# Conditioned Mamba block with cluster-routed dense layer over 64 short sequences

A Trainium2 kernel in Tile, and a series of changes to it. Each change is traced through the code, then its result is given.

The kernel runs 32 iterations, one for each of four token tiles and eight head groups. Each iteration projects, convolves along the sequence, scans, and has its gated output added later into the `acc` tile of its token tile. TensorE forms most products in PSUM banks of tag `mm`, and `mm_split` and `dt_mm` take each fp32 operand as high and low F32R halves; ScalarE, VectorE and GpSimd evaluate, copy and split. After the eighth group of a token tile, `outp_end` stores `acc` into the DRAM tiles `x1_d` and `x1p_d`. The closing part is a list `units` of closures: `conv` reads `x1p_d` through `pr` tiles, `c2_xpose` transposes and splits, and `route` scores clusters, before a dense layer and `finish` write `out`. PE and sync instructions keep the order of the code, while tracked dependences and slot releases order the rest.

## The inputs

The reference program's inputs, by name, type and shape:

~~~text
x: float32 [64, 32, 512]
cond_128: float32 [64, 128]
fside_S_0: float32 [32]
L0_cond_W0: float32 [128, 128]
L0_cond_b0: float32 [128]
L0_cond_W1: float32 [128, 128]
L0_cond_b1: float32 [128]
L0_cond_W2: float32 [128, 8]
L0_cond_b2: float32 [8]
L0_cond_weight: float32 [8, 32, 32, 1]
L0_cond_bias_k: float32 [8, 32]
L0_attn_in_proj_w: float32 [10304, 512]
L0_attn_conv_weight: float32 [6144, 4]
L0_attn_conv_bias: float32 [6144]
L0_attn_dt_bias: float32 [64]
L0_attn_A_log: float32 [64]
L0_attn_D: float32 [64]
L0_attn_norm_weight: float32 [4096]
L0_attn_out_proj_w: float32 [512, 4096]
L0_cond2_weight: float32 [32, 8, 9]
L0_cond2_c_weight: float32 [32, 128]
L0_ffn_weight: float32 [512, 512]
L0_ffn_bias: float32 [512]
L0_ffn_centroids: float32 [64, 512]
L0_ffn_assignments: int32 [512]
~~~

## The kernel

This version passes the check below.

~~~python
from contextlib import ExitStack
import concourse.bass as bass
import concourse.tile as tile
from concourse import mybir
from concourse._compat import with_exitstack
F32 = mybir.dt.float32
F32R = mybir.dt.float32r
BF16 = mybir.dt.bfloat16
AF = mybir.ActivationFunctionType
ALU = mybir.AluOpType
AX = mybir.AxisListType
PSUM = bass.MemoryType.PSUM
DRAM = bass.MemoryType.DRAM
P = 128
NB = 64
L = 32
DM = 512
NG = 8
HPG = 8
NT = 4
TOK = 512
NBG = 4
KC = 4
EPS = 1e-05
THRESHOLD = 0.01
INV_TEMPERATURE = 10.0
@with_exitstack
def mamba_block_kernel(
    ctx: ExitStack,
    tc: tile.TileContext,
    x_in, pack1, pack2, wk, win, wdt, wout, tw, wf, bf, cent, asg, cl_in, out,
):
    nc = tc.nc
    const = ctx.enter_context(tc.tile_pool(name="const", bufs=1))
    dram = ctx.enter_context(tc.tile_pool(name="dram", bufs=1, space=DRAM))
    x1_d = [dram.tile([16, L, DM], F32, tag=f"x1_{t}", name=f"x1_{t}") for t in range(NT)]
    x1p_d = [dram.tile([4, P, 4, P], F32, tag=f"x1p_{t}", name=f"x1p_{t}") for t in range(NT)]
    wsp_d = [
        dram.tile([P, 2, KC, P], F32, tag=f"wsp_{n}", name=f"wsp_{n}") for n in range(10 * NG)
    ]
    wos_d = [dram.tile([P, 2, KC, DM], F32, tag=f"wos_{g}", name=f"wos_{g}") for g in range(NG)]
    da_d = [dram.tile([P, 256], F32, tag=f"da_{t}", name=f"da_{t}") for t in range(NT)]
    PACK1 = (("condT", NB), ("w0", P), ("w1", P), ("w2", 8), ("b2", 8), ("b0", 1), ("b1", 1))
    PACK2 = (
        ("ident", P), ("cw", P), ("convw", 192), ("convb", 48), ("dsk", 32), ("nw", 32),
        ("same", L), ("pick", 8), ("bk", L), ("dtb", 1), ("alog", 1), ("fs", 1),
    )
    def packed(ap, fields, name, eng):
        n = sum(f[1] for f in fields)
        t = const.tile([P, n], F32, tag=name, name=name)
        eng.dma_start(out=t, in_=ap)
        r, at = {}, 0
        for k, m in fields:
            r[k] = t[:, at : at + m]
            at += m
        return r
    k1 = packed(pack1, PACK1, "pack1", nc.sync)
    ones = const.tile([P, P], F32, tag="ones", name="ones")
    nc.vector.memset(ones, 1.0)
    warm = const.tile([P, 1], F32, tag="warm", name="warm")
    nc.scalar.activation(warm, ones[:, 0:1], AF.Gelu)
    mhalf = const.tile([P, NBG], F32, tag="mhalf", name="mhalf")
    nc.vector.memset(mhalf, -0.5)
    main = ExitStack()
    sb = main.enter_context(tc.tile_pool(name="sb", bufs=1))
    ps = main.enter_context(tc.tile_pool(name="ps", bufs=1, space=PSUM))
    def bank(name, rows=P, cols=TOK):
        return ps.tile([rows, cols], F32, tag="mm", name=name, bufs=7)
    abd = const.tile([P, NBG, P], F32, tag="abd", name="abd")
    nc.vector.memset(abd, 0.0)
    bbd = const.tile([P, NBG, P], F32, tag="bbd", name="bbd")
    nc.vector.memset(bbd, 0.0)
    wk_s = const.tile([P, L, 8], F32, tag="wk_s", name="wk_s")
    nc.sync.dma_start(out=wk_s, in_=wk)
    acc_of = {}
    def load_acc(T):
        acc = sb.tile([P, NBG, DM], F32, tag="acc", name=f"acc{T}", bufs=2)
        nc.sync.dma_start(
            out=acc,
            in_=x_in[16 * T : 16 * T + 16].rearrange("(g b) s d -> (b s) g d", g=NBG),
        )
        acc_of[T] = acc
    load_acc(0)
    k2 = packed(pack2, PACK2, "pack2", nc.sync)
    ident, same, bk_s = k2["ident"], k2["same"], k2["bk"]
    convw_s = k2["convw"].rearrange("p (c k) -> p c k", k=4)
    convb_s, nw_s = k2["convb"], k2["nw"]
    xw = const.tile([P, NG, 4, 4], F32, tag="xw", name="xw")
    xb = const.tile([P, NG, 4], F32, tag="xb", name="xb")
    xd = const.tile([P, NG, 2], F32, tag="xd", name="xd")
    skip = const.tile([P, NG, 2, L], F32, tag="skip", name="skip")
    dta = const.tile([P, 2], F32, tag="dta", name="dta")
    wdt_s = sb.tile([P, KC, P], F32, tag="raw", name="wdt_s", bufs=4)
    nc.sync.dma_start(out=wdt_s, in_=wdt)
    h1_ps = ps.tile([P, NB], F32, tag="gs", name="h1_ps", bufs=1)
    nc.tensor.matmul(h1_ps, lhsT=k1["w0"], rhs=k1["condT"], start=True, stop=True)
    h1 = const.tile([P, NB], F32, tag="h1", name="h1")
    nc.scalar.activation(h1, h1_ps, AF.Gelu, bias=k1["b0"])
    h2_ps = ps.tile([P, NB], F32, tag="gs", name="h2_ps", bufs=1)
    nc.tensor.matmul(h2_ps, lhsT=k1["w1"], rhs=h1, start=True, stop=True)
    h2 = const.tile([P, NB], F32, tag="h2", name="h2")
    nc.scalar.activation(h2, h2_ps, AF.Gelu, bias=k1["b1"])
    agg_of = {}
    def attend(T):
        h2r = sb.tile([P, 16, L], F32, tag="y", name=f"h2r{T}", bufs=3)
        nc.vector.tensor_copy(
            h2r, h2[:, 16 * T : 16 * T + 16].unsqueeze(2).to_broadcast([P, 16, L])
        )
        lg_ps = bank(f"lg_ps{T}", P, 32).rearrange("p (g k) -> p g k", g=NBG)
        for bg in range(NBG):
            nc.tensor.matmul(
                lg_ps[:, bg, :],
                lhsT=h2r[:, 4 * bg : 4 * bg + 4, :].rearrange("p b i -> p (b i)"),
                rhs=k1["w2"],
                start=True,
                stop=True,
            )
        full = [P, NBG, 8]
        lg = sb.tile(full, F32, tag="lg", name=f"lg{T}", bufs=1)
        nc.vector.tensor_tensor(lg, lg_ps, k1["b2"].unsqueeze(1).to_broadcast(full), ALU.add)
        mx = sb.tile([P, NBG], F32, tag="mx", name=f"mx{T}", bufs=2)
        nc.vector.tensor_reduce(mx, lg, AX.X, ALU.max)
        nc.vector.tensor_tensor(lg, lg, mx.unsqueeze(2).to_broadcast(full), ALU.subtract)
        att = sb.tile(full, F32, tag="att", name=f"att{T}", bufs=1)
        nc.scalar.activation(att, lg, AF.Exp)
        sm = sb.tile([P, NBG], F32, tag="sm", name=f"sm{T}", bufs=2)
        nc.vector.tensor_reduce(sm, att, AX.X, ALU.add)
        nc.vector.reciprocal(sm, sm)
        nc.vector.tensor_tensor(att, att, sm.unsqueeze(2).to_broadcast(full), ALU.mult)
        agg = sb.tile([P, NBG, L], F32, tag="agg", name=f"agg{T}", bufs=1)
        nc.vector.tensor_tensor(lg, att, k2["pick"].unsqueeze(1).to_broadcast(full), ALU.mult)
        asel = sb.tile([P, NBG], F32, tag="asel", name=f"asel{T}", bufs=1)
        nc.vector.tensor_reduce(asel, lg, AX.X, ALU.add)
        tmps = {}
        for bg in (3, 0, 1, 2):
            tmp = sb.tile([P, L, 8], F32, tag="aggt", name=f"aggt{T}_{bg}", bufs=2)
            (nc.gpsimd if bg == 3 else nc.vector).tensor_tensor(
                tmp, wk_s, att[:, bg, :].unsqueeze(1).to_broadcast([P, L, 8]), ALU.mult
            )
            tmps[bg] = tmp
            if bg < 3:
                nc.vector.tensor_reduce(agg[:, bg, :], tmp, AX.X, ALU.add)
        agg_of[T] = nc.vector.tensor_reduce(agg[:, 3, :], tmps[3], AX.X, ALU.add).ins
        for q in range(4):
            r = slice(32 * q, 32 * q + 32)
            nc.scalar.copy(abd[r, :, r], agg[r])
            nc.gpsimd.tensor_tensor(
                bbd[r, :, r],
                asel[r].unsqueeze(2).to_broadcast([32, NBG, L]),
                bk_s[r, :].unsqueeze(1).to_broadcast([32, NBG, L]),
                ALU.mult,
            )
    def mm_split(o, a_hi, a_lo, b_hi, b_lo, n):
        last = 3 * n - 1
        j = 0
        for a, b in ((a_hi, b_hi), (a_lo, b_hi), (a_hi, b_lo)):
            for k in range(n):
                nc.tensor.matmul(o, lhsT=a(k), rhs=b(k), start=j == 0, stop=j == last)
                j += 1
    hid_of, cast_of = {}, {}
    def cond(T):
        acc = acc_of[T]
        hid = sb.tile([P, 2, KC, TOK], F32R, tag="hid", name=f"hid{T}", bufs=2)
        hid_hi, hid_lo = hid[:, 0], hid[:, 1]
        hid_of[T] = (hid_hi, hid_lo)
        for k in range(KC):
            h_ps = bank(f"h_ps{T}_{k}")
            for bg in range(NBG):
                nc.tensor.matmul(
                    h_ps[:, 128 * bg : 128 * bg + 128],
                    lhsT=acc[:, bg, 128 * k : 128 * k + 128],
                    rhs=abd[:, bg, :],
                    start=True,
                    stop=True,
                )
            if k == 0:
                b_ps = bank(f"b_ps{T}")
                nc.tensor.matmul(
                    b_ps, lhsT=ones, rhs=bbd.rearrange("p g t -> p (g t)"), start=True, stop=True
                )
                cb_t = sb.tile([P, TOK], F32, tag="y", name=f"cb{T}", bufs=3)
                nc.scalar.copy(cb_t, b_ps)
            h_sb = sb.tile([P, TOK], F32, tag="y", name=f"h_sb{T}_{k}", bufs=3)
            nc.vector.tensor_tensor(h_sb, h_ps, cb_t, ALU.add)
            cast_of[T] = nc.scalar.copy(hid_hi[:, k, :], h_sb).ins
            nc.vector.tensor_tensor(
                hid_lo[:, k, :], h_sb, hid_hi[:, k, :].bitcast(F32), ALU.subtract
            )
            yield
    ctxT = const.tile([P, NB], F32, tag="ctxT", name="ctxT")
    wdt_hi = const.tile([P, 2, KC, P], F32R, tag="wdt_hi", name="wdt_hi")
    wdt_lo = const.tile([P, 2, KC, P], F32R, tag="wdt_lo", name="wdt_lo")
    e1 = const.tile([P, 1], F32, tag="e1", name="e1")
    e2 = const.tile([P, 1], F32, tag="e2", name="e2")
    def setup_x():
        cwx = k2["convw"][:, 0:128].rearrange("p (g q k) -> p q g k", q=4, k=4)
        cbx = convb_s[:, 0:32].rearrange("p (g q) -> p q g", q=4)
        cdx = k2["dsk"].rearrange("p (g q) -> p q g", q=4)
        for q in range(4):
            r = slice(32 * q, 32 * q + 32)
            for c in range(4):
                a = slice(32 * c, 32 * c + 32)
                nc.gpsimd.tensor_copy(xw[r, :, c, :], cwx[a, q])
                nc.gpsimd.tensor_copy(xb[r, :, c], cbx[a, q])
            for f in range(2):
                nc.gpsimd.tensor_copy(xd[r, :, f], cdx[64 * f : 64 * f + 32, q])
        for f in range(2):
            nc.gpsimd.tensor_tensor(
                skip[:, :, f, :],
                xd[:, :, f].unsqueeze(2).to_broadcast([P, NG, L]),
                same.unsqueeze(1).to_broadcast([P, NG, L]),
                ALU.mult,
            )
    def setup_rest():
        at = sum(w for _, w in PACK2[:-3])
        for q in range(4):
            for hh in range(2):
                for f in range(2):
                    r = 32 * q + 16 * hh + 8 * f
                    nc.sync.dma_start(
                        out=dta[r : r + 8], in_=pack2[2 * q + f : 64 : 8, at : at + 2]
                    )
        wz = sb.tile([P, 2, KC, P], F32, tag="dt", name="wz", bufs=1)
        nc.vector.memset(wz, 0.0)
        wv = wdt_s[:, :, 0:64].rearrange("p k (g q f) -> p f k q g", q=4, f=2)
        for hh in range(2):
            dst = wz[:, hh].rearrange("p k (q h f g) -> p h f k q g", q=4, h=2, f=2)
            for f in range(2):
                nc.vector.tensor_copy(dst[:, hh, f], wv[:, f])
        nc.scalar.copy(wdt_hi, wz)
        nc.vector.tensor_tensor(wdt_lo, wz, wdt_hi.bitcast(F32), ALU.subtract)
        ac = const.tile([P, 2], F32, tag="ac", name="ac")
        nc.vector.tensor_scalar(ac[:, 0:1], dta[:, 1:2], 88.0, None, ALU.min)
        nc.vector.tensor_scalar(ac[:, 1:2], dta[:, 1:2], 88.0, 0.0, ALU.subtract, ALU.max)
        nc.vector.tensor_scalar(ac[:, 1:2], ac[:, 1:2], 80.0, None, ALU.min)
        nc.scalar.activation(e1, ac[:, 0:1], AF.Exp)
        nc.scalar.activation(e2, ac[:, 1:2], AF.Exp)
        ct_ps = ps.tile([P, NB], F32, tag="gs", name="ct_ps", bufs=1)
        nc.tensor.matmul(ct_ps, lhsT=k2["cw"], rhs=k1["condT"], start=True, stop=True)
        nc.vector.tensor_scalar(ctxT, ct_ps, k2["fs"], None, ALU.add)
    dtt_of, m_of = {}, {}
    def dt_mm(T):
        hid_hi, hid_lo = hid_of[T]
        d_ps = bank(f"d_ps{T}")[:, 0:256]
        n = 0
        for a, b in ((wdt_hi, hid_hi), (wdt_lo, hid_hi), (wdt_hi, hid_lo)):
            for hh in range(2):
                for k in range(KC):
                    nc.tensor.matmul(
                        d_ps, lhsT=a[:, hh, k, :], rhs=b[:, k, 256 * hh : 256 * hh + 256],
                        start=n == 0, stop=n == 23,
                    )
                    n += 1
        return d_ps
    def dt_stage(T):
        d_ps = dt_mm(T)
        w = sb.tile([P, 5, 256], F32, tag="dt", name=f"dt{T}", bufs=1)
        v, e, s, q, m = (w[:, n] for n in range(5))
        nc.vector.tensor_scalar(v, d_ps, dta[:, 0:1], None, ALU.add)
        nc.scalar.activation(e, v, AF.Abs)
        nc.scalar.activation(e, e, AF.Exp, scale=-1.0)
        yield
        nc.vector.tensor_scalar(s, e, 2.0, None, ALU.add)
        nc.vector.reciprocal(s, s)
        nc.vector.tensor_tensor(s, s, e, ALU.mult)
        nc.vector.tensor_tensor(e, s, s, ALU.mult)
        yield
        nc.vector.tensor_scalar(q, e, 1.0 / 15.0, None, ALU.mult)
        for c in (13.0, 11.0, 9.0, 7.0, 5.0, 3.0):
            nc.vector.scalar_tensor_tensor(q, q, 1.0 / c, e, ALU.add, ALU.mult)
            if c in (11.0, 5.0):
                yield
        nc.vector.scalar_tensor_tensor(q, q, 1.0, s, ALU.add, ALU.mult)
        nc.vector.tensor_scalar(v, v, 0.0, None, ALU.max)
        yield
        nc.vector.scalar_tensor_tensor(v, q, 2.0, v, ALU.mult, ALU.add)
        nc.vector.tensor_scalar(m, v, e1, 1.0e4, ALU.mult, ALU.min)
        nc.vector.tensor_scalar(m, m, e2, 200.0, ALU.mult, ALU.min)
        nc.scalar.activation(m, m, AF.Exp, scale=-1.0)
        nc.vector.memset(m.rearrange("h (b t) -> h b t", t=L)[:, :, 0:1], 0.0)
        m_of[T] = m
        dtt = sb.tile([P, 8, L], F32, tag="dtt", name=f"dtt{T}", bufs=2)
        nc.vector.transpose(dtt.rearrange("p b j -> p (b j)"), v)
        dtt_of[T] = dtt.rearrange("p b (h g) -> p h b g", h=4)
        yield
    def da_store(T):
        nc.sync.dma_start(out=da_d[T], in_=m_of.pop(T))
    ORDER = [("B", 0), ("C", 0), ("x", 0), ("z", 0), ("x", 1), ("z", 1),
             ("x", 2), ("z", 2), ("x", 3), ("z", 3)]
    def chunk_id(g, kind, c):
        if kind == "z":
            return 4 * g + c
        if kind == "x":
            return 32 + 4 * g + c
        return (64 if kind == "B" else 72) + g
    raws = {}
    splits = {}
    def w_tile(n):
        return sb.tile([P, 2, KC, P], F32R, tag="wsp", name=f"wsp{n}", bufs=7)
    def w_load(n):
        i, c = divmod(n, 10)
        if i >= NT * NG:
            return
        if i >= NG:
            w = w_tile(n)
            nc.sync.dma_start(out=w.bitcast(F32), in_=wsp_d[n % (10 * NG)])
            splits[n] = w
            return
        w = sb.tile([P, KC, P], F32, tag="raw", name=f"w{n}", bufs=4)
        kind, k = ORDER[c]
        if kind == "x":
            for q in range(4):
                nc.sync.dma_start(
                    out=w[:, :, 32 * q : 32 * q + 32],
                    in_=win[32 + 4 * i + q][:, :, 32 * k : 32 * k + 32],
                )
        else:
            nc.sync.dma_start(out=w, in_=win[chunk_id(i, kind, k)])
        raws[n] = w
    ahead = [0]
    def w_ahead(n):
        while ahead[0] <= n + (5 if ahead[0] < 10 * NG else 6):
            w_load(ahead[0])
            ahead[0] += 1
    def w_split(n):
        if n >= NG * 10:
            return
        w = raws.pop(n)
        t = w_tile(n)
        nc.scalar.copy(t[:, 0], w)
        nc.gpsimd.tensor_tensor(t[:, 1], w, t[:, 0].bitcast(F32), ALU.subtract)
        splits[n] = t
    keep = []
    state = {}
    def chunk(i, c):
        n = 10 * i + c
        g = i % NG
        kind, k = ORDER[c]
        st = state[i]
        w_ahead(n)
        with tc.issue_after(cast_of[0]):
            w_split(n + 3)
        for m, t in keep:
            nc.sync.dma_start(out=wsp_d[m], in_=t.bitcast(F32))
        keep.clear()
        w2 = splits.pop(n)
        if i < NG:
            keep.append((n, w2))
        hi, lo = w2[:, 0], w2[:, 1]
        hid_hi, hid_lo = hid_of[i // NG]
        o = bank(f"mm{n}")
        mm_split(
            o,
            lambda q: hi[:, q, :],
            lambda q: lo[:, q, :],
            lambda q: hid_hi[:, q, :],
            lambda q: hid_lo[:, q, :],
            KC,
        )
        tag, bufs = {"B": ("B", 2), "C": ("C", 2), "x": ("x", 4), "z": ("z", 6)}[kind]
        t = sb.tile([P, TOK], F32, tag=tag, name=f"{kind}{n}", bufs=bufs)
        if kind == "z":
            nc.scalar.activation(t, o, AF.Silu)
        else:
            if kind == "x":
                taps, bias = xw[:, g, k, :], xb[:, g, k : k + 1]
            else:
                cc = chunk_id(g, kind, k) - 32
                taps, bias = convw_s[:, cc, :], convb_s[:, cc : cc + 1]
            nc.scalar.activation(t, o, AF.Identity, bias=bias, scale=taps[:, 3:4])
            ov = o.rearrange("p (b t) -> p b t", t=L)
            tv = t.rearrange("p (b t) -> p b t", t=L)
            for d in (1, 2, 3):
                nc.vector.scalar_tensor_tensor(
                    tv[:, :, d:],
                    ov[:, :, : L - d],
                    taps[:, 3 - d : 4 - d],
                    tv[:, :, d:],
                    ALU.mult,
                    ALU.add,
                )
            nc.scalar.activation(t, t, AF.Silu)
        st[(kind, k)] = t
    def flip(i, k):
        st = state[i]
        t = st.pop(("x", k))
        if k == 0:
            st["xs"] = sb.tile([P, 16, 4, L], F32, tag="xs", name=f"xs{i}", bufs=1)
        nc.vector.transpose(st["xs"][:, :, k], t.rearrange("p (n t) -> p n t", t=L))
    def da_load(i):
        T, g = divmod(i, NG)
        da = sb.tile([P, 4, 256], F32, tag="da", name=f"da{i}", bufs=1)
        for q in range(4):
            src = da_d[T][32 * q : 32 * q + 32].rearrange("(h g) x -> g h x", g=NG)[g]
            nc.sync.dma_start(
                out=da[32 * q : 32 * q + 32], in_=src.partition_broadcast(32)
            )
        state[i]["da"] = da
    def scan(i):
        T, g = divmod(i, NG)
        st = state[i]
        src = sb.tile([P, 4, 8, L], F32, tag="src", name=f"src{i}", bufs=1)
        nc.gpsimd.tensor_tensor(
            src,
            dtt_of[T][:, :, :, g].unsqueeze(3).to_broadcast([P, 4, 8, L]),
            same.unsqueeze(1).unsqueeze(1).to_broadcast([P, 4, 8, L]),
            ALU.mult,
        )
        flat = src.rearrange("p h b t -> p (h b t)")
        nc.vector.tensor_tensor_scan(
            flat, st.pop("da").rearrange("p h x -> p (h x)"), flat, 0.0, ALU.mult, ALU.add
        )
        st["dec"] = src
    def gram(i, hh):
        st = state[i]
        if hh == 0:
            st["g_ps"] = ps.tile([P, 16, L], F32, tag="gs", name=f"g_ps{i}", bufs=1)
        b, c = st[("B", 0)], st[("C", 0)]
        for n in range(8 * hh, 8 * hh + 8):
            at = slice(32 * n, 32 * n + 32)
            for q in range(4):
                nc.tensor.matmul(
                    st["g_ps"][32 * q : 32 * q + 32, n, :],
                    lhsT=b[:, at], rhs=c[:, at], start=True, stop=True,
                )
    def decay(i):
        st = state[i]
        dec = st["dec"].rearrange("p (h f) b t -> p h f (b t)", h=2)
        gv = st.pop("g_ps").rearrange("p (h b) t -> p h (b t)", h=2)
        nc.vector.tensor_tensor(
            dec, dec, gv.unsqueeze(2).to_broadcast([P, 2, 2, 256]), ALU.mult
        )
        for f in range(2):
            d = st["dec"].rearrange("p (h f) b t -> p f h b t", h=2)[:, f]
            nc.vector.tensor_tensor(
                d,
                d,
                skip[:, i % NG, f].unsqueeze(1).unsqueeze(1).to_broadcast([P, 2, 8, L]),
                ALU.add,
            )
    def y_part(i, a, e):
        st = state[i]
        if a == 0:
            st["y"] = [bank(f"y{i}_{q}") for q in range(4)]
        for n in range(a, e):
            hh, b = divmod(n, 8)
            for f in range(2):
                for q in range(4):
                    r = slice(32 * q, 32 * q + 32)
                    nc.tensor.matmul(
                        st["y"][q][64 * f : 64 * f + 64, 32 * n : 32 * n + 32],
                        lhsT=st["xs"][r, n, 2 * f : 2 * f + 2].rearrange("p e x -> p (e x)"),
                        rhs=st["dec"][r, 2 * hh + f, b, :],
                        start=True,
                        stop=True,
                    )
    def yend(i, c):
        g = i % NG
        st = state[i]
        cc = 4 * g + c
        y = st["y"][c]
        y2 = sb.tile([P, TOK], F32, tag="y2", name=f"y2{i}_{c}", bufs=3)
        nc.scalar.activation(y2, y, AF.Square)
        z = st.pop(("z", c))
        nc.vector.scalar_tensor_tensor(
            z, y, nw_s[:, cc : cc + 1], z, ALU.mult, ALU.mult
        )
        if c == 0:
            st["y2"] = y2
            st["yhi"] = sb.tile([P, 4, TOK], F32R, tag="yhi", name=f"yhi{i}", bufs=1)
            st["ylo"] = sb.tile([P, 4, TOK], F32R, tag="ylo", name=f"ylo{i}", bufs=1)
        else:
            nc.gpsimd.tensor_tensor(y2, st["y2"], y2, ALU.add)
            st["y2"] = y2
        hi, lo = st["yhi"][:, c, :], st["ylo"][:, c, :]
        nc.scalar.copy(hi, z)
        nc.vector.tensor_tensor(lo, z, hi.bitcast(F32), ALU.subtract)
    def sumsq(i):
        st = state[i]
        ys = st.pop("y2")
        yt = sb.tile([P, 16, L], F32, tag="y2", name=f"yt{i}", bufs=3)
        nc.vector.transpose(yt.rearrange("p b c -> p (b c)"), ys)
        part = sb.tile([P, 16], F32, tag="part", name=f"part{i}", bufs=2)
        nc.vector.tensor_reduce(part, yt, AX.X, ALU.add)
        st["part"] = part
    def sumsq2(i):
        st = state[i]
        part = st.pop("part")
        s_ps = bank(f"s_ps{i}", P, NBG)
        pv = part.rearrange("p (g b) -> p b g", b=4)
        for q in range(4):
            nc.tensor.matmul(
                s_ps[32 * q : 32 * q + 32, :], lhsT=same, rhs=pv[:, q, :], start=True, stop=True
            )
        var = sb.tile([P, NBG], F32, tag="var", name=f"var{i}", bufs=2)
        nc.vector.tensor_scalar(var, s_ps, 1.0 / 512.0, EPS, ALU.mult, ALU.add)
        r = sb.tile([P, NBG], F32, tag="r", name=f"r{i}", bufs=2)
        nc.gpsimd.tensor_tensor(r, var, mhalf, ALU.pow)
        st["r"] = r
    wo_of, wo_new = {}, []
    def wo_load(i):
        T, g = divmod(i, NG)
        t = sb.tile([P, 2, 4, DM], F32R, tag="wo", name=f"wo{i}", bufs=1)
        wo_of[i] = (t[:, 0], t[:, 1])
        if T:
            for h in range(2):
                nc.sync.dma_start(out=t[:, h].bitcast(F32), in_=wos_d[g][:, h])
            return
        for k in range(4):
            w = sb.tile([P, DM], F32, tag="raw", name=f"wor{i}_{k}", bufs=4)
            nc.sync.dma_start(out=w, in_=wout[g, :, k, :])
            nc.scalar.copy(t[:, 0, k, :], w)
            nc.gpsimd.tensor_tensor(t[:, 1, k, :], w, t[:, 0, k, :].bitcast(F32), ALU.subtract)
        wo_new.append((g, t))
    def wo_store():
        for g, t in wo_new:
            nc.sync.dma_start(out=wos_d[g], in_=t.bitcast(F32))
        wo_new.clear()
    def outp(i, bg):
        T, g = divmod(i, NG)
        st = state[i]
        hi, lo = wo_of[i]
        c = slice(128 * bg, 128 * bg + 128)
        o = bank(f"o{i}_{bg}")
        mm_split(
            o,
            lambda k: st["yhi"][:, k, c],
            lambda k: st["ylo"][:, k, c],
            lambda k: hi[:, k, :],
            lambda k: lo[:, k, :],
            4,
        )
        st[("o", bg)] = o
    def outp_end(i, bg):
        T, g = divmod(i, NG)
        st = state[i]
        o = st.pop(("o", bg))
        acc = acc_of[T]
        nc.vector.scalar_tensor_tensor(
            acc[:, bg, :], o, st["r"][:, bg : bg + 1], acc[:, bg, :], ALU.mult, ALU.add
        )
        if g == NG - 1:
            nc.gpsimd.dma_start(
                out=x1_d[T][4 * bg : 4 * bg + 4].rearrange("b s d -> (b s) d"),
                in_=acc[:, bg, :],
            )
            rows = x1p_d[T][bg].rearrange("(s f) b m -> b s f m", f=4)
            for b in range(4):
                (nc.sync if T == NT - 1 else nc.gpsimd).dma_start(
                    out=rows[b],
                    in_=acc[32 * b : 32 * b + 32, bg, :].rearrange("s (f m) -> s f m", f=4),
                )
    w_ahead(-2)
    attend(0)
    w_ahead(-1)
    p_of, c2_of, ffn = {}, {}, {}
    hits = {}
    def p_load(j):
        pr = sb.tile([P, 4, 130], F32, tag="wsp", name=f"pr{j}", bufs=7)
        T, jj = divmod(j, 4)
        nc.vector.memset(pr[:, :, 0:1], 0.0)
        nc.vector.memset(pr[:, :, 129:130], 0.0)
        nc.sync.dma_start(out=pr[:, :, 1:129], in_=x1p_d[T][jj])
        p_of[j] = pr
    tww = const.tile([P, 3, 32], F32, tag="tww", name="tww")
    ctxr = const.tile([P, 16, 4], F32, tag="ctxr", name="ctxr")
    def turned_setup():
        twr = sb.tile([P, 3, P], F32, tag="raw", name="twr", bufs=4)
        rows = tw.rearrange("(f s) d n -> s f (d n)", f=4)
        for f in range(4):
            nc.sync.dma_start(out=twr[f:P:4].rearrange("s d n -> s (d n)"), in_=rows[:, f])
        for q in range(4):
            r = slice(32 * q, 32 * q + 32)
            nc.gpsimd.tensor_copy(
                tww[r].rearrange("p d (f c) -> p d f c", f=4),
                twr[r].rearrange("p d (f o) -> p d f o", f=4)[:, :, :, 8 * q : 8 * q + 8],
            )
        back = sb.tile([P, 4, P], F32, tag="y", name="back", bufs=3)
        turn = sb.tile([P, 4, P], F32, tag="y", name="turn", bufs=3)
        by_o = ident.rearrange("p (f q c) -> p q f c", f=4, q=4)
        by_q = ident.rearrange("p (q f c) -> p q f c", f=4, q=4)
        for r in range(4):
            bo = back[:, r].rearrange("p (f q c) -> p q f c", f=4, q=4)
            bq = turn[:, r].rearrange("p (q f c) -> p q f c", f=4, q=4)
            for q in range(4):
                nc.gpsimd.tensor_copy(bo[:, q], by_q[:, (q + r) % 4])
                nc.gpsimd.tensor_copy(bq[:, (q + r) % 4], by_o[:, q])
        ffn["back"] = back
        ct = ctxT.rearrange("p (t r b) -> p r t b", r=4, b=4)
        cr = ctxr.rearrange("p (t r) b -> p r t b", r=4)
        o = bank("turn_ps")[:, 0:NB].rearrange("p (r t b) -> p r t b", r=4, b=4)
        for r in range(4):
            nc.tensor.matmul(o[:, r], lhsT=turn[:, r], rhs=ct[:, r], start=True, stop=True)
        for r in range(4):
            nc.vector.tensor_copy(cr[:, r], o[:, r])
    def split_load(src, shape, name, tg, bufs):
        raw = sb.tile(shape, F32, tag="raw", name=name + "r", bufs=4)
        nc.sync.dma_start(out=raw, in_=src)
        hi = sb.tile(shape, F32R, tag=tg, name=name + "h", bufs=bufs)
        lo = sb.tile(shape, F32R, tag=tg, name=name + "l", bufs=bufs)
        nc.scalar.copy(hi, raw)
        nc.gpsimd.tensor_tensor(lo, raw, hi.bitcast(F32), ALU.subtract)
        ffn[name] = (hi, lo)
    def ffn_start():
        ffn["next"] = 0
        p_more(5)
        ffn["qsel"] = const.tile([P, 16], F32, tag="qsel", name="qsel")
        ffn["ones"] = const.tile([P, P], BF16, tag="ones_b", name="ones_b")
        nc.vector.memset(ffn["ones"], 1.0)
    def c2_tiles(T):
        if T < 2:
            t = sb.tile([P, 2, 4, TOK], F32R, tag="hid", name=f"c2_{T}", bufs=2)
            return t[:, 0], t[:, 1]
        tags = (("xs", 1), ("acc", 2)) if T == 2 else (("yhi", 1), ("ylo", 1))
        return tuple(
            sb.tile([P, 4, TOK], F32R, tag=tg, name=f"c2_{T}_{tg}", bufs=nb) for tg, nb in tags
        )
    def p_more(n):
        for _ in range(n):
            j = ffn["next"]
            if j < 12:
                p_load(j)
                ffn["next"] = j + 1
    def conv(js):
        src = [p_of.pop(j) for j in js]
        o = [bank(f"cv{j}") for j in js]
        for d in range(3):
            for j, s, t in zip(js, src, o):
                for q in range(4):
                    at = 32 * ((q + j) % 4)
                    rows = slice(32 * q, 32 * q + 32)
                    nc.tensor.matmul(
                        t[at : at + 32].rearrange("p (b m) -> p b m", b=4),
                        lhsT=tww[rows, d, :],
                        rhs=s[rows, :, d : d + 128],
                        start=d == 0,
                        stop=d == 2,
                    )
        for j, t in zip(js, o):
            tg, nb = (("B", 2), ("C", 2), ("x", 4))[2 if j // 4 % 2 else j % 2]
            c2 = sb.tile([P, 4, P], F32, tag=tg, name=f"c2s{j}", bufs=nb)
            nc.vector.tensor_tensor(
                c2,
                t.rearrange("p (b m) -> p b m", b=4),
                ctxr[:, j].unsqueeze(2).to_broadcast([P, 4, P]),
                ALU.add,
            )
            ffn[("c2", j)] = c2
        p_more(len(js))
    def c2_xpose(j):
        T, jj = divmod(j, 4)
        c2 = ffn.pop(("c2", j))
        if jj == 0:
            c2_of[T] = c2_tiles(T)
        o = bank(f"ctp{j}").rearrange("p (b f o) -> p b f o", b=4, f=4)
        for b in range(4):
            nc.tensor.transpose(
                o[:, b].rearrange("p f o -> p (f o)"),
                c2[:, b, :],
                ffn["back"][:, j % 4, :],
            )
        src = o.rearrange("p b f o -> p f b o")
        cols = slice(128 * jj, 128 * jj + 128)
        hi, lo = (t[:, :, cols].rearrange("p f (b o) -> p f b o", o=L) for t in c2_of[T])
        nc.scalar.copy(hi, src)
        nc.vector.tensor_tensor(lo, src, hi.bitcast(F32), ALU.subtract)
    def route(T):
        ct_hi, ct_lo = ffn["ct"]
        c2_hi, c2_lo = c2_of[T]
        o = bank(f"lo{T}", 64)
        mm_split(
            o,
            lambda k: ct_hi[:, k, :],
            lambda k: ct_lo[:, k, :],
            lambda k: c2_hi[:, k, :],
            lambda k: c2_lo[:, k, :],
            4,
        )
        ls = sb.tile([64, TOK], F32, tag="y2", name=f"ls{T}", bufs=3)
        nc.scalar.copy(ls, o)
        ffn[("ls", T)] = ls
    def route2(T):
        ls = ffn.pop(("ls", T))
        t_ps = ps.tile([P, NBG, 64], F32, tag="gs", name=f"lt{T}", bufs=1)
        for bg in range(NBG):
            nc.tensor.transpose(
                t_ps[:, bg, :], ls[:, 128 * bg : 128 * bg + 128], ident[:64, :64]
            )
        full = [P, NBG, 64]
        mx = sb.tile([P, NBG], F32, tag="mx", name=f"rmx{T}", bufs=2)
        nc.vector.tensor_reduce(mx, t_ps, AX.X, ALU.max)
        d = sb.tile(full, F32, tag="aggt", name=f"d{T}", bufs=2)
        nc.vector.tensor_tensor(d, t_ps, mx.unsqueeze(2).to_broadcast(full), ALU.subtract)
        nc.scalar.activation(d, d, AF.Exp, scale=INV_TEMPERATURE)
        sm = sb.tile([P, NBG], F32, tag="sm", name=f"rsm{T}", bufs=2)
        nc.vector.tensor_reduce(sm, d, AX.X, ALU.add)
        nc.vector.reciprocal(sm, sm)
        nc.vector.tensor_tensor(d, d, sm.unsqueeze(2).to_broadcast(full), ALU.mult)
        hit = sb.tile(full, BF16, tag="hit", name=f"hit{T}", bufs=4)
        nc.vector.tensor_scalar(hit, d, THRESHOLD, None, ALU.is_gt)
        nc.vector.tensor_reduce(ffn["qsel"][:, 4 * T : 4 * T + 4], hit, AX.X, ALU.max)
        hits[T] = hit
    def at(f, *a):
        return lambda: f(*a)
    units = [at(conv, (0, 1)), at(conv, (2, 3)), at(conv, (4, 5, 6, 7))]
    units += [at(c2_xpose, j) for j in range(4)]
    units += [at(conv, (8, 9, 10, 11)), at(route, 0)]
    units += [at(c2_xpose, j) for j in range(4, 8)]
    units += [at(route2, 0), at(route, 1)]
    units += [at(c2_xpose, j) for j in range(8, 12)]
    units += [at(route2, 1), at(route, 2), at(conv, (12, 13, 14, 15)), at(route2, 2)]
    units += [at(c2_xpose, j) for j in range(12, 16)]
    def unit(n=1):
        for _ in range(n):
            units.pop(0)()
    NI = NT * NG
    def out_step(i, bg):
        outp(i, bg)
        if bg == 0:
            sumsq2(i)
        outp_end(i, bg)
        if bg == 3:
            state.pop(i)
            wo_of.pop(i)
    order = ExitStack()
    order.enter_context(
        tc.manual_schedule(engines={mybir.EngineType.PE, mybir.EngineType.SP})
    )
    w_split(0)
    with tc.issue_after(agg_of[0]):
        setup_rest()
    for _ in cond(0):
        pass
    dt_steps = dt_stage(0)
    next(dt_steps)
    with tc.issue_after(cast_of[0]):
        w_split(1)
        w_split(2)
    setup_x()
    cond_steps = iter(())
    for i in range(NI):
        j = i - 1
        T, g = divmod(i, NG)
        state[i] = {}
        chunk(i, 0)
        if i and g == 0:
            da_store(T)
        chunk(i, 1)
        if i == 0:
            for _ in dt_steps:
                pass
        if j >= 0:
            y_part(j, 6, 11)
        chunk(i, 2)
        chunk(i, 3)
        if i:
            da_load(i)
        if j >= 0:
            y_part(j, 11, 16)
            yend(j, 0)
        chunk(i, 4)
        flip(i, 0)
        gram(i, 0)
        wo_store()
        if j >= 0:
            yend(j, 1)
        if g == 6 and T + 1 < NT:
            cond_steps = cond(T + 1)
        if g == 7 and T + 1 < NT:
            dt_steps = dt_stage(T + 1)
        chunk(i, 5)
        if i == 0:
            da_store(0)
            da_load(0)
        scan(i)
        if j >= 0:
            yend(j, 2)
        next(cond_steps, None)
        next(dt_steps, None)
        if g == 5 and T + 1 < NT:
            attend(T + 1)
            load_acc(T + 1)
        chunk(i, 6)
        flip(i, 1)
        gram(i, 1)
        if j >= 0:
            yend(j, 3)
            sumsq(j)
        decay(i)
        next(dt_steps, None)
        chunk(i, 7)
        if j >= 0:
            out_step(j, 0)
        next(cond_steps, None)
        next(dt_steps, None)
        chunk(i, 8)
        flip(i, 2)
        if j >= 0:
            out_step(j, 1)
        next(cond_steps, None)
        next(dt_steps, None)
        if i == NI - 3:
            turned_setup()
        if i == NI - 1:
            ffn_start()
        chunk(i, 9)
        flip(i, 3)
        next(dt_steps, None)
        if j >= 0:
            out_step(j, 2)
            out_step(j, 3)
        next(cond_steps, None)
        next(dt_steps, None)
        y_part(i, 0, 6)
        wo_load(i)
    j = NI - 1
    unit(1)
    y_part(j, 6, 11)
    unit(1)
    y_part(j, 11, 16)
    for c in range(4):
        yend(j, c)
    sumsq(j)
    split_load(cent, [P, 4, 64], "ct", "z", 6)
    unit(5)
    unit(2)
    for bg in range(4):
        out_step(j, bg)
    wf_t = sb.tile([P, 2, 4, DM], F32R, tag="wo", name="wf_t", bufs=1)
    wf_hi, wf_lo = wf_t[:, 0], wf_t[:, 1]
    for k in range(4):
        unit(2)
        wr = sb.tile([P, DM], F32, tag="raw", name=f"wfr{k}", bufs=4)
        nc.sync.dma_start(out=wr, in_=wf[:, k, :])
        nc.scalar.copy(wf_hi[:, k, :], wr)
        nc.gpsimd.tensor_tensor(wf_lo[:, k, :], wr, wf_hi[:, k, :].bitcast(F32), ALU.subtract)
    for j in range(12, 16):
        p_load(j)
    asg_i = sb.tile([64, DM], mybir.dt.int32, tag="y2", name="asg_i", bufs=3)
    nc.sync.dma_start(out=asg_i, in_=asg.partition_broadcast(64))
    cl = const.tile([64, 2], F32, tag="cl", name="cl")
    nc.sync.dma_start(out=cl, in_=cl_in)
    asg_f = sb.tile([64, DM], F32, tag="y2", name="asg_f", bufs=3)
    nc.vector.tensor_copy(asg_f, asg_i)
    br = sb.tile([P, 2, DM], F32, tag="da", name="br", bufs=1)
    bias_b, rsel = br[:, 0], br[:, 1]
    nc.sync.dma_start(out=bias_b, in_=bf.partition_broadcast(P))
    unit(len(units))
    oh = sb.tile([64, DM], BF16, tag="B", name="oh", bufs=2)
    nc.vector.tensor_scalar(oh, asg_f, cl[:, 0:1], None, ALU.is_equal)
    oh2 = sb.tile([64, DM], BF16, tag="B", name="oh2", bufs=2)
    nc.vector.tensor_scalar(oh2, asg_f, cl[:, 1:2], None, ALU.is_equal)
    nc.vector.tensor_tensor(oh, oh, oh2, ALU.max)
    fo, x1t = {}, {}
    def x1_load(j):
        T, jj = divmod(j, 4)
        tg, nb = (("raw", 4), ("x", 4))[j % 2]
        x1 = sb.tile([P, DM], F32, tag=tg, name=f"x1s{j}", bufs=nb)
        nc.sync.dma_start(
            out=x1, in_=x1_d[T][4 * jj : 4 * jj + 4].rearrange("b s d -> (b s) d")
        )
        x1t[j] = x1
    def dense(j, lo=0, hi=DM):
        T, jj = divmod(j, 4)
        cols = slice(128 * jj, 128 * jj + 128)
        c2_hi, c2_lo = c2_of[T]
        o = bank(f"fo{j}_{lo}")[:, : hi - lo]
        mm_split(
            o,
            lambda k: c2_hi[:, k, cols],
            lambda k: c2_lo[:, k, cols],
            lambda k: wf_hi[:, k, lo:hi],
            lambda k: wf_lo[:, k, lo:hi],
            4,
        )
        fo[(j, lo)] = o
    for j in range(6):
        x1_load(j)
    dense(0)
    route(3)
    dense(1)
    route2(3)
    dense(2)
    cnt_ps = ps.tile([64, 2], F32, tag="gs", name="cnt_ps", bufs=1)
    for n in range(16):
        nc.tensor.matmul(
            cnt_ps, lhsT=hits[n // 4][:, n % 4, :], rhs=ffn["ones"][:, 0:2],
            start=n == 0, stop=n == 15,
        )
    csel = const.tile([64, 1], F32, tag="csel", name="csel")
    nc.vector.tensor_scalar(csel, cnt_ps[:, 0:1], 0.5, None, ALU.is_gt)
    crep = const.tile([64, P], BF16, tag="crep", name="crep")
    nc.vector.tensor_scalar(crep, ffn["ones"][:64, :], csel, None, ALU.mult)
    dense(3)
    r_ps = ps.tile([P, DM], F32, tag="gs", name="r_ps", bufs=1)
    nc.tensor.matmul(r_ps, lhsT=crep, rhs=oh, start=True, stop=True)
    nc.scalar.copy(rsel, r_ps)
    bm = sb.tile([P, DM], F32, tag="dt", name="bm", bufs=1)
    nc.vector.tensor_tensor(bm, bias_b, rsel, ALU.mult)
    def finish(j, lo=0, hi=DM):
        q = ffn["qsel"][:, j : j + 1]
        o = fo.pop((j, lo))
        x1 = x1t[j]
        nc.vector.scalar_tensor_tensor(
            x1[:, lo:hi], bm[:, lo:hi], q, x1[:, lo:hi], ALU.mult, ALU.add
        )
        d = sb.tile([P, hi - lo], F32, tag="y", name=f"fd{j}_{lo}", bufs=3)
        nc.vector.scalar_tensor_tensor(d, o, q, rsel[:, lo:hi], ALU.mult, ALU.mult)
        nc.vector.tensor_tensor(d, d, x1[:, lo:hi], ALU.add)
        nc.sync.dma_start(
            out=out[4 * j : 4 * j + 4].rearrange("b s d -> (b s) d")[:, lo:hi], in_=d
        )
    for j in range(4, 16):
        if j + 2 < 16:
            x1_load(j + 2)
        finish(j - 4)
        if j < 15:
            dense(j)
    dense(15, 0, 256)
    for j in range(12, 15):
        finish(j)
    dense(15, 256, 512)
    finish(15, 0, 256)
    finish(15, 256, 512)
    order.close()
    main.close()
_INS = ["x_in", "pack1", "pack2", "wk", "win", "wdt", "wout", "tw", "wf", "bf", "cent", "asg", "cl_in"]
def _layout(inputs):
    import numpy as np
    g = {k: np.asarray(v) for k, v in inputs.items()}
    def dperm(a, axis):
        a = np.moveaxis(a, axis, -1)
        s = a.shape
        a = a.reshape(s[:-1] + (128, 4)).swapaxes(-1, -2).reshape(s)
        return np.moveaxis(a, -1, axis)
    def col(v):
        return v.reshape(-1, 1)
    r = {}
    r["x_in"] = dperm(g["x"], 2)
    r["wk"] = np.tile(g["L0_cond_weight"][..., 0].transpose(2, 1, 0), (4, 1, 1))
    bk = np.zeros((32, 32), np.float32)
    bk[:8] = g["L0_cond_bias_k"]
    g1 = [
        g["cond_128"].T, g["L0_cond_W0"], g["L0_cond_W1"], g["L0_cond_W2"],
        np.tile(g["L0_cond_b2"], (128, 1)), col(g["L0_cond_b0"]), col(g["L0_cond_b1"]),
    ]
    r["pack1"] = np.concatenate(g1, axis=1)
    g2 = [
        np.eye(128, dtype=np.float32),
        np.tile(g["L0_cond2_c_weight"].T, (1, 4)),
        g["L0_attn_conv_weight"].reshape(48, 128, 4).transpose(1, 0, 2).reshape(128, 192),
        g["L0_attn_conv_bias"].reshape(48, 128).T,
        np.repeat(g["L0_attn_D"], 64).reshape(32, 128).T,
        g["L0_attn_norm_weight"].reshape(32, 128).T,
        np.tile(np.eye(32, dtype=np.float32), (4, 1)),
        np.tile(np.eye(32, 8, dtype=np.float32), (4, 1)),
        np.tile(bk, (4, 1)),
        col(np.tile(g["L0_attn_dt_bias"], 2)),
        col(np.tile(g["L0_attn_A_log"], 2)),
        col(np.tile(g["fside_S_0"], 4)),
    ]
    r["pack2"] = np.concatenate(g2, axis=1)
    w = dperm(g["L0_attn_in_proj_w"], 1)
    r["win"] = w[:10240].reshape(80, 128, 4, 128).transpose(0, 3, 2, 1)
    r["wdt"] = np.tile(w[10240:].reshape(64, 4, 128).transpose(2, 1, 0), (1, 1, 2))
    r["wout"] = dperm(g["L0_attn_out_proj_w"], 0).T.reshape(8, 4, 128, 512).transpose(0, 2, 1, 3)
    cw9 = g["L0_cond2_weight"]
    tw = np.zeros((4, 32, 3, 4, 32), np.float32)
    for f in range(4):
        for d in range(3):
            for f2 in range(4):
                k = 4 + 4 * (d - 1) + f - f2
                if 0 <= k < 9:
                    for q in range(4):
                        s = slice(8 * q, 8 * q + 8)
                        tw[f, s, d, f2, s] = cw9[s, :, k].T
    r["tw"] = tw.reshape(128, 3, 128)
    wf = dperm(dperm(g["L0_ffn_weight"], 0), 1)
    r["wf"] = wf.T.reshape(4, 128, 512).transpose(1, 0, 2)
    r["bf"] = dperm(g["L0_ffn_bias"], 0)
    r["cent"] = dperm(g["L0_ffn_centroids"], 1).T.reshape(4, 128, 64).transpose(1, 0, 2)
    r["asg"] = dperm(g["L0_ffn_assignments"], 0)
    c = np.arange(64, dtype=np.float32)
    r["cl_in"] = np.stack([c, np.arange(-64, 0).astype(np.float32)], axis=1)
    return {k: np.ascontiguousarray(v) for k, v in r.items()}
def kernel(**inputs):
    import numpy as _np
    import concourse.bacc as _bacc
    import concourse.tile as _tile
    from concourse import mybir as _mybir
    from concourse.bass_utils import run_bass_kernel_spmd as _run
    nc = _bacc.Bacc("TRN2", target_bir_lowering=False, num_devices=1)
    arrays, args = {}, []
    laid = _layout(inputs)
    for name in _INS:
        a = laid[name]
        arrays[f"in_{name}_dram"] = a
        args.append(
            nc.dram_tensor(f"in_{name}_dram", a.shape, _mybir.dt.from_np(a.dtype), kind="ExternalInput").ap()
        )
    args.append(
        nc.dram_tensor("out_0_dram", (64, 32, 512), _mybir.dt.from_np(_np.dtype("float32")), kind="ExternalOutput").ap()
    )
    with _tile.TileContext(nc) as tc:
        mamba_block_kernel(tc, *args)
    r = _run(nc, [arrays], core_ids=[0])
    o = r.results[0]["out_0_dram"].reshape(64, 32, 4, 128)
    return _np.ascontiguousarray(o.transpose(0, 1, 3, 2)).reshape(64, 32, 512)
~~~

## The check

Each version is built for the chip and then run in the instruction-level simulator with its race detector on. The run must end, and the outputs must be finite and agree with the reference within bounds. A version can fail by a data race (a PSUM bank conflict among them), a semaphore race, a deadlock, NaN or inf, wrong values, a read of memory that it has not written, or a refusal by the build. The simulator fills memory that was never written with NaN and refuses most reads of bytes that still belong to an earlier tile. Tile gives a tile its slot at its first write; tiles of one tag take their slots in the order in which the code first writes them, while other ready work may be reordered; a deadlock over slots is found when the kernel is built.

## Change 1, to the kernel above

This one passes the check and is taken as given; a later change starts from it.

~~~diff
--- before.py
+++ after.py
@@ -607,6 +607,13 @@
         ffn["qsel"] = const.tile([P, 16], F32, tag="qsel", name="qsel")
         ffn["ones"] = const.tile([P, P], BF16, tag="ones_b", name="ones_b")
         nc.vector.memset(ffn["ones"], 1.0)
+    def p_split(j):
+        pr = p_of.pop(j)
+        t = sb.tile([P, 2, 4, 130], F32R, tag="wsp", name=f"ps{j}", bufs=7)
+        hi, lo = t[:, 0], t[:, 1]
+        nc.scalar.copy(hi, pr)
+        nc.gpsimd.tensor_tensor(lo, pr, hi.bitcast(F32), ALU.subtract)
+        ffn[("p", j)] = (hi, lo)
     def c2_tiles(T):
         if T < 2:
             t = sb.tile([P, 2, 4, TOK], F32R, tag="hid", name=f"c2_{T}", bufs=2)
~~~

## Change 2, to the kernel above

~~~diff
--- before.py
+++ after.py
@@ -567,8 +567,10 @@
     def turned_setup():
         twr = sb.tile([P, 3, P], F32, tag="raw", name="twr", bufs=4)
         rows = tw.rearrange("(f s) d n -> s f (d n)", f=4)
-        for f in range(4):
-            nc.sync.dma_start(out=twr[f:P:4].rearrange("s d n -> s (d n)"), in_=rows[:, f])
+        for k in range(32):
+            nc.sync.dma_start(
+                out=twr[4 * k : 4 * k + 4].rearrange("f d n -> f (d n)"), in_=rows[k]
+            )
         for q in range(4):
             r = slice(32 * q, 32 * q + 32)
             nc.gpsimd.tensor_copy(
@@ -821,8 +823,8 @@
     for c in range(4):
         yend(j, c)
     sumsq(j)
+    unit(5)
     split_load(cent, [P, 4, 64], "ct", "z", 6)
-    unit(5)
     unit(2)
     for bg in range(4):
         out_step(j, bg)
~~~

The change loads `twr` with 32 DMAs of four adjacent partitions instead of four partition-strided ones, and moves `split_load` of `cent` behind `unit(5)`. Two things are to be checked: whether partition `4 * k + f` of `twr` receives row `32 * f + k` of `tw`, and whether `ffn["ct"]` is set before `route(0)` reads it.

`rows` views `tw` as `"(f s) d n -> s f (d n)"` with `f=4`, so row `f` of `rows[k]` is row `32 * f + k` of `tw`, 384 floats long. The destination `twr[4 * k : 4 * k + 4]` calls its four partitions `f`, so partition `4 * k + f` takes that row. The 32 trips write 32 × 4 = 128 partitions, each once, and the copies into `tww` depend on all of them. `x1p_d` is stored as `"(s f) b m -> b s f m"`, so `conv` contracts over the same index.

The two `unit(1)` calls use up the first two `conv` entries. `unit(5)` then runs `conv` on 4 to 7 and `c2_xpose` 0 to 3, none of which reads `ffn["ct"]`. `split_load` sets it, and `unit(2)` runs `conv` on 8 to 11 and then `route(0)`, the first reader.

The sync queue now issues `p_load(9)` to `p_load(11)` before the `cent` load. Their `wsp` slots are freed by `conv` matmuls already issued on PE, so the load is reached.

Verdict: it passes the check.

Result: the version passed the check.

## Change 3, on top of change 2

~~~diff
--- before.py
+++ after.py
@@ -620,9 +620,9 @@
     def p_more(n):
         for _ in range(n):
             j = ffn["next"]
-            if j < 12:
+            if j < 16:
                 p_load(j)
-                ffn["next"] = j + 1
+            ffn["next"] = j + 1
     def conv(js):
         src = [p_of.pop(j) for j in js]
         o = [bank(f"cv{j}") for j in js]
~~~

The change raises the bound in `p_more` from 12 to 16 and advances `ffn["next"]` on every pass. Two things are to be checked: whether every `p_load` that reads `x1p_d[3]` comes after the stores in `outp_end` that fill it, and whether `conv((12, 13, 14, 15))` pops tiles from `p_of` that hold the finished rows.

`ffn_start` loads 0 to 4, and each `conv` ends in `p_more(len(js))`. The first two convs load 5 to 8. `unit(5)` starts with `conv` on 4 to 7, whose four passes load 9, 10, 11 and now 12. `unit(2)` starts with `conv` on 8 to 11, which loads 13, 14 and 15. Both calls stand above the last `out_step(j, bg)` loop, where `outp_end` with `T` = 3 and `g == NG - 1` makes the only stores into `x1p_d[3]`. Sync work keeps code order, and a load written before the stores depends on none of them. `p_load(12)` therefore reads `x1p_d[3][0]` while every element is still unwritten, which is NaN in the simulator.

`conv((12, 13, 14, 15))` runs in `unit(len(units))`, after `for j in range(12, 16):` has called `p_load(j)` again and replaced the four entries of `p_of`. It pops tiles loaded after the stores. The early tiles feed no matmul, so a chip would not be harmed; the early read of unwritten memory alone breaks the check.

Verdict: it produces NaN or inf.

Result: the version produced NaN or inf.

~~~text
NonfiniteError: x1p_3_67 has 65536 nan elements, 100%
~~~

## Change 4, on top of change 2

~~~diff
--- before.py
+++ after.py
@@ -546,7 +546,7 @@
             )
             rows = x1p_d[T][bg].rearrange("(s f) b m -> b s f m", f=4)
             for b in range(4):
-                (nc.sync if T == NT - 1 else nc.gpsimd).dma_start(
+                nc.gpsimd.dma_start(
                     out=rows[b],
                     in_=acc[32 * b : 32 * b + 32, bg, :].rearrange("s (f m) -> s f m", f=4),
                 )
~~~

The change issues the last token tile's stores into `x1p_d` from the GpSimd queue, as for the other tiles, instead of the sync queue. Two things are to be checked: whether `p_load(12)` to `p_load(15)` on the sync queue wait for those stores to land, and whether the `acc` slot they read stays untouched until they finish.

`outp_end` for `i` = 31 updates `acc[:, bg, :]` on VectorE and then starts four stores into `x1p_d[3][bg]`. The loop that calls `p_load(j)` for 12 to 15 stands below all four `out_step(j, bg)` calls, so each load follows the stores of its rows in code and waits for their completion. The Trainium skill, page "DMA: Bandwidth & Descriptors", states that the full semaphore count means all data has landed, whichever engine issued the DMA. The wait closes no circle: the stores need `outp` and `sumsq2`, which precede `conv((12, 13, 14, 15))` on PE, and GpSimd's `wf_lo` work needs `wr` loads that precede `p_load(12)` on sync.

Tag `acc` has two slots and five tiles: four token tiles, then `c2_tiles(2)`, first written by `c2_xpose(8)` in the fourth `unit(2)` of the `wf` loop. A slot passes on only after every accessor of its tile, DMA reads included, has finished. Within the last `acc`, each `bg` block has its final update before its stores. The stores read settled data.

Verdict: it passes the check.

Result: the version passed the check.

## Change 5, on top of change 1

~~~diff
--- before.py
+++ after.py
@@ -567,8 +567,10 @@
     def turned_setup():
         twr = sb.tile([P, 3, P], F32, tag="raw", name="twr", bufs=4)
         rows = tw.rearrange("(f s) d n -> s f (d n)", f=4)
-        for f in range(4):
-            nc.sync.dma_start(out=twr[f:P:4].rearrange("s d n -> s (d n)"), in_=rows[:, f])
+        for k in range(32):
+            nc.sync.dma_start(
+                out=twr[4 * k : 4 * k + 4].rearrange("f d n -> f (d n)"), in_=rows[k]
+            )
         for q in range(4):
             r = slice(32 * q, 32 * q + 32)
             nc.gpsimd.tensor_copy(
@@ -828,8 +830,8 @@
     for c in range(4):
         yend(j, c)
     sumsq(j)
+    unit(5)
     split_load(cent, [P, 4, 64], "ct", "z", 6)
-    unit(5)
     unit(2)
     for bg in range(4):
         out_step(j, bg)
~~~

The change fills `twr` by 32 DMAs over four neighbouring partitions each and runs `unit(5)` ahead of `split_load` of `cent`. Two things are to be checked: whether the `raw` and `z` slots that `split_load` takes come free without a wait on later sync or PE work, and whether `twr[4 * k : 4 * k + 4]` matches `rows[k]` in row order.

`wo_load` returns early once `T` is nonzero, and `w_load` takes `raw` only for `i < NG`. The last five `raw` tiles before that of `split_load` are therefore the four of `wo_load(7)`, read in their own split, and `twr`, read by the GpSimd copies into `tww` at `i == NI - 3`. Of four slots, three have been idle since the first token tile. `z` has six slots; the last four tiles are consumed by the `yend(j, c)` calls above `sumsq(j)`, which wait on PE only for matmuls issued earlier, those of `y_part` and of the previous `outp`. Ahead of the `cent` load, sync now issues `p_load(9)` to `p_load(11)`, and their `wsp` slots come from convs already issued. No later work is waited on, and `route(0)`, in the following `unit(2)`, finds `ffn["ct"]` set.

`rows[k]` has four rows, and its row `f` is row `32 * f + k` of `tw`. The slice `twr[4 * k : 4 * k + 4]` puts it in partition `4 * k + f`, the index by which `x1p_d` is stored as `(s f)`. The 32 trips cover 128 partitions once each.

Verdict: it passes the check.

Result: the version passed the check.

## Change 6, on top of change 2

~~~diff
--- before.py
+++ after.py
@@ -563,7 +563,7 @@
         nc.sync.dma_start(out=pr[:, :, 1:129], in_=x1p_d[T][jj])
         p_of[j] = pr
     tww = const.tile([P, 3, 32], F32, tag="tww", name="tww")
-    ctxr = const.tile([P, 16, 4], F32, tag="ctxr", name="ctxr")
+    ctxr = const.tile([P, 8, 2, 2, 2], F32, tag="ctxr", name="ctxr")
     def turned_setup():
         twr = sb.tile([P, 3, P], F32, tag="raw", name="twr", bufs=4)
         rows = tw.rearrange("(f s) d n -> s f (d n)", f=4)
@@ -588,13 +588,14 @@
                 nc.gpsimd.tensor_copy(bo[:, q], by_q[:, (q + r) % 4])
                 nc.gpsimd.tensor_copy(bq[:, (q + r) % 4], by_o[:, q])
         ffn["back"] = back
-        ct = ctxT.rearrange("p (t r b) -> p r t b", r=4, b=4)
-        cr = ctxr.rearrange("p (t r) b -> p r t b", r=4)
-        o = bank("turn_ps")[:, 0:NB].rearrange("p (r t b) -> p r t b", r=4, b=4)
+        ct = ctxT.rearrange("p (j e h b) -> p j e h b", e=2, h=2, b=2)
+        o = bank("turn_ps")[:, 0:NB].rearrange("p (r j b) -> p r j b", r=4, b=2)
         for r in range(4):
-            nc.tensor.matmul(o[:, r], lhsT=turn[:, r], rhs=ct[:, r], start=True, stop=True)
+            nc.tensor.matmul(
+                o[:, r], lhsT=turn[:, r], rhs=ct[:, :, r // 2, r % 2], start=True, stop=True
+            )
         for r in range(4):
-            nc.vector.tensor_copy(cr[:, r], o[:, r])
+            nc.vector.tensor_copy(ctxr[:, :, r // 2, r % 2], o[:, r])
     def split_load(src, shape, name, tg, bufs):
         raw = sb.tile(shape, F32, tag="raw", name=name + "r", bufs=4)
         nc.sync.dma_start(out=raw, in_=src)
@@ -604,8 +605,8 @@
         nc.gpsimd.tensor_tensor(lo, raw, hi.bitcast(F32), ALU.subtract)
         ffn[name] = (hi, lo)
     def ffn_start():
-        ffn["next"] = 0
-        p_more(5)
+        for j in range(6):
+            p_load(j)
         ffn["qsel"] = const.tile([P, 16], F32, tag="qsel", name="qsel")
         ffn["ones"] = const.tile([P, P], BF16, tag="ones_b", name="ones_b")
         nc.vector.memset(ffn["ones"], 1.0)
@@ -617,38 +618,35 @@
         return tuple(
             sb.tile([P, 4, TOK], F32R, tag=tg, name=f"c2_{T}_{tg}", bufs=nb) for tg, nb in tags
         )
-    def p_more(n):
-        for _ in range(n):
-            j = ffn["next"]
-            if j < 12:
-                p_load(j)
-                ffn["next"] = j + 1
-    def conv(js):
+    def conv(n):
+        js = (2 * n, 2 * n + 1)
         src = [p_of.pop(j) for j in js]
-        o = [bank(f"cv{j}") for j in js]
+        o = [bank(f"cv{j}").rearrange("p (b m) -> p b m", b=4) for j in js]
         for d in range(3):
-            for j, s, t in zip(js, src, o):
+            for r in range(4):
+                e, h = divmod(r, 2)
+                bs = slice(2 * h, 2 * h + 2)
                 for q in range(4):
-                    at = 32 * ((q + j) % 4)
+                    at = 32 * ((q + r) % 4)
                     rows = slice(32 * q, 32 * q + 32)
                     nc.tensor.matmul(
-                        t[at : at + 32].rearrange("p (b m) -> p b m", b=4),
+                        o[e][at : at + 32, bs, :],
                         lhsT=tww[rows, d, :],
-                        rhs=s[rows, :, d : d + 128],
+                        rhs=src[e][rows, bs, d : d + 128],
                         start=d == 0,
                         stop=d == 2,
                     )
-        for j, t in zip(js, o):
-            tg, nb = (("B", 2), ("C", 2), ("x", 4))[2 if j // 4 % 2 else j % 2]
+        cx = ctxr.rearrange("p j e h b -> p (j e) (h b)")
+        for e, j in enumerate(js):
+            tg, nb = (("B", 2), ("C", 2), ("x", 4), ("x", 4))[j % 4]
             c2 = sb.tile([P, 4, P], F32, tag=tg, name=f"c2s{j}", bufs=nb)
             nc.vector.tensor_tensor(
-                c2,
-                t.rearrange("p (b m) -> p b m", b=4),
-                ctxr[:, j].unsqueeze(2).to_broadcast([P, 4, P]),
-                ALU.add,
+                c2, o[e], cx[:, j].unsqueeze(2).to_broadcast([P, 4, P]), ALU.add
             )
             ffn[("c2", j)] = c2
-        p_more(len(js))
+        for j in (2 * n + 6, 2 * n + 7):
+            if j < 16:
+                p_load(j)
     def c2_xpose(j):
         T, jj = divmod(j, 4)
         c2 = ffn.pop(("c2", j))
@@ -659,7 +657,7 @@
             nc.tensor.transpose(
                 o[:, b].rearrange("p f o -> p (f o)"),
                 c2[:, b, :],
-                ffn["back"][:, j % 4, :],
+                ffn["back"][:, 2 * (j % 2) + b // 2, :],
             )
         src = o.rearrange("p b f o -> p f b o")
         cols = slice(128 * jj, 128 * jj + 128)
@@ -702,16 +700,15 @@
         nc.vector.tensor_scalar(hit, d, THRESHOLD, None, ALU.is_gt)
         nc.vector.tensor_reduce(ffn["qsel"][:, 4 * T : 4 * T + 4], hit, AX.X, ALU.max)
         hits[T] = hit
-    def at(f, *a):
-        return lambda: f(*a)
-    units = [at(conv, (0, 1)), at(conv, (2, 3)), at(conv, (4, 5, 6, 7))]
-    units += [at(c2_xpose, j) for j in range(4)]
-    units += [at(conv, (8, 9, 10, 11)), at(route, 0)]
-    units += [at(c2_xpose, j) for j in range(4, 8)]
-    units += [at(route2, 0), at(route, 1)]
-    units += [at(c2_xpose, j) for j in range(8, 12)]
-    units += [at(route2, 1), at(route, 2), at(conv, (12, 13, 14, 15)), at(route2, 2)]
-    units += [at(c2_xpose, j) for j in range(12, 16)]
+    units = [lambda n=n: conv(n) for n in range(2)]
+    for j in range(16):
+        units.append(lambda j=j: c2_xpose(j))
+        if j % 2 and j < 12:
+            units.append(lambda j=j: conv(j // 2 + 2))
+        if j % 4 == 0 and j:
+            units.append(lambda j=j: route(j // 4 - 1))
+        if j % 4 == 1 and j > 1:
+            units.append(lambda j=j: route2(j // 4 - 1))
     def unit(n=1):
         for _ in range(n):
             units.pop(0)()
@@ -823,9 +820,9 @@
     for c in range(4):
         yend(j, c)
     sumsq(j)
-    unit(5)
+    unit(2)
     split_load(cent, [P, 4, 64], "ct", "z", 6)
-    unit(2)
+    unit(4)
     for bg in range(4):
         out_step(j, bg)
     wf_t = sb.tile([P, 2, 4, DM], F32R, tag="wo", name="wf_t", bufs=1)
@@ -836,8 +833,6 @@
         nc.sync.dma_start(out=wr, in_=wf[:, k, :])
         nc.scalar.copy(wf_hi[:, k, :], wr)
         nc.gpsimd.tensor_tensor(wf_lo[:, k, :], wr, wf_hi[:, k, :].bitcast(F32), ALU.subtract)
-    for j in range(12, 16):
-        p_load(j)
     asg_i = sb.tile([64, DM], mybir.dt.int32, tag="y2", name="asg_i", bufs=3)
     nc.sync.dma_start(out=asg_i, in_=asg.partition_broadcast(64))
     cl = const.tile([64, 2], F32, tag="cl", name="cl")
~~~

The change makes `conv` work on pairs, rotating quadrants per half-tile rather than per tile, and reorders `units` and the `p_load` calls. Two things are to be checked: whether each half `bs` of `o[e]` keeps its `has_written` bits from `d == 0` through `d == 2`, and whether `x1p_d[3]` is written before `conv` issues the loads that read it.

`o[e]` is one 2 KiB bank of 512 fp32 columns, and each `bs` covers 256 of them. At `d == 0`, `r` = 0 with `q` = 1 writes partitions 32 to 63 of `cv0` from `tww` rows 32 to 63. Three matmuls later, `r` = 1 with `q` = 0 writes the same partitions from rows 0 to 31. Their columns are disjoint, and only PE program order relates them. The Trainium skill, page "PSUM — Partial Sum Buffer", states that unordered writes from different row tiles of one tiling mode into one bank and quadrant collide. `conv(0)`, the first unit, fails here.

The bits are lost too: `start=True` for `r` = 1 clears the whole bank in that quadrant, so at `d == 1` the first half overwrites its `d == 0` sum. That is a later trip of the loop.

`unit(4)` runs `conv(2)`, `c2_xpose` 2 and 3, and `conv(3)`, which loads 12 and 13 from `x1p_d[3]` above the last `out_step` loop that fills it. This third fault also comes later, since `pr12` needs one of seven `wsp` slots that `conv(0)` and its successors release.

Verdict: it fails with a data race.

Result: the version failed with a data race.

~~~text
PsumBankConflict: PSUM bank conflict (core 0): PE WRITE(cv0_17478) and the earlier PE WRITE(cv0_17478) both use PSUM bank 1, partitions 32-63, and nothing orders them: the earlier instruction is PE instruction #11705 and engine PE is only synchronized with PE instructions through #11631. PSUM collision: two Tensor Engine matmuls from different row tiles (stationary operands at SBUF partitions 32 and 0, tiling mode 32x32) write the same PSUM bank quadrant (partitions 32-63 and 32-63) without ordering. The PE array runs different row tiles of one tiling mode concurrently; on trn2 this is NRT error 1004 (PSUM_COLLISION) at 4 or more fp32 columns per matmul and silently wrong sums at 1-2 columns. Order the two with a semaphore wait, or put them on different banks. (neuron-cc's scheduler fences such pairs, in a pass concourse does not run; Tile serializes the accesses to each PSUM bank.)
[cut]
~~~
